# A change to a kernel

A Trainium2 kernel in raw Bass. Each change is traced through the code before it is run; then its result is given, and at the end why.

## The inputs

From the reference program:

~~~python
kernel_name = 'mk_conv_attn_hybrid_d2_conv_nchw256_r2_5ba38e'
~~~

The reference program's inputs, by name, type and shape:

~~~text
x: float32 [2, 128, 32, 32]
L0_conv_wq: float32 [128, 128]
L0_conv_bq: float32 [128]
L0_conv_wk: float32 [128, 128]
L0_conv_bk: float32 [128]
L0_conv_wv: float32 [128, 128]
L0_conv_bv: float32 [128]
L0_conv_gamma: float32 [128]
L0_conv_beta: float32 [128]
L1_attn_Wqkv: float32 [128, 3072]
L1_attn_bqkv: float32 [3072]
L1_attn_W0: float32 [1024, 128]
L1_attn_b0: float32 [128]
L1_ffn_Wr: float32 [128, 8]
L1_ffn_br: float32 [8]
L1_ffn_W1: float32 [8, 128, 256]
L1_ffn_b1: float32 [8, 256]
L1_ffn_W2: float32 [8, 256, 128]
L1_ffn_b2: float32 [8, 128]
L1_ffn_gamma: float32 [128]
L1_ffn_beta: float32 [128]
~~~

## The kernel

This version passes the check below. Parts that the changes do not touch are left out, as marked.

~~~python
from contextlib import ExitStack
import concourse.bass as bass
from concourse import mybir
F32 = mybir.dt.float32
BF16 = mybir.dt.bfloat16
F32R = mybir.dt.float32r
U32 = mybir.dt.uint32
ALU = mybir.AluOpType
ACT = mybir.ActivationFunctionType
AX_X = mybir.AxisListType.X
P = 128
NEG = -1.0e30
BIG = 3.0e38
BAND_KEYS = 362
def build(nc, t):
    x_in, out = t["x"], t["out"]
    B, C, H, W = x_in.shape
    HW = H * W
    N = B * HW
    assert C == P and W == 32 and B == 2
    GN_SIZE = C // 32
    BAND = BAND_KEYS
    KEYS = 3 * P
    BLOCKS = HW // P
    RUN = 16
    LINES = HW // RUN
    SHEARED = HW + RUN * RUN
    BUFS = 4
    D = C
    HEADS = t["L1_attn_Wqkv"].shape[1] // (3 * D)
    GROUP_AT = [0]
    for r in range(3):
        GROUP_AT.append(GROUP_AT[-1] + (HW - r + 2) // 3)
    SCORE_SCALE = float(D) ** -0.5
    TILES = HW // P
    PER_IMAGE = TILES
    E = t["L1_ffn_Wr"].shape[1]
    FF = t["L1_ffn_W1"].shape[2]
    FC = FF // P
    TOPK = 2
    CAPACITY = float(-(-N * 1.25 // E))
    def segments(section, image):
        first_row = (2 * section + image) * HW
        pieces = []
        for r in range(3):
            lo, hi = GROUP_AT[r], GROUP_AT[r + 1]
            cuts = [lo] + [c for c in (512,) if lo < c < hi] + [hi]
            for a, b in zip(cuts, cuts[1:]):
                pieces.append((a, b - a, (first_row + r) % 3, (first_row + r) // 3 + a - lo))
        return pieces
    def groups(section, image):
        first_row = (2 * section + image) * HW
        return [(GROUP_AT[r], GROUP_AT[r + 1], (first_row + r) % 3, (first_row + r) // 3) for r in range(3)]
    ctx = ExitStack()
    with ctx:
        def sb(name, shape, dt=F32):
            return ctx.enter_context(nc.sbuf_tensor(name, shape, dt))
        def sem(name):
            return ctx.enter_context(nc.semaphore(name))
        ps = ctx.enter_context(nc.psum_tensor("ps", [P, 8 * 512], F32))
        def bank(n, lo=0, hi=512, rows=P):
            return ps[0:rows, n * 512 + lo:n * 512 + hi]
        def slot(n, lo=0, hi=1024):
            return ps[:, n * 1024 + lo:n * 1024 + hi]
# ... lines 65 to 75 left out
        NVEC = 8
        NROWS = NVEC + E * FC + E
        NCOLS = NROWS + 3 * HEADS
        cols = sb("cols", [P, NCOLS])
        VEC = {n: cols[:, i:i + 1] for i, n in enumerate(
# ... lines 81 to 86 left out
        bqkv_q = sb("bqkv_q", [P, 3, HEADS])
        w0 = sb("w0", [P, HEADS, D])
        w1 = sb("w1", [P, E, FF])
        w2 = sb("w2", [P, E, FC, D])
# ... lines 91 to 95 left out
        with ExitStack() as conv_only:
            conv_k_hi, conv_k_lo = (
                conv_only.enter_context(nc.sbuf_tensor(n, [P, 2, HW], F32R)) for n in ("conv_k_hi", "conv_k_lo"))
# ... lines 99 to 105 left out
        ROWS = N // P
# ... lines 107 to 113 left out
        with ExitStack() as early:
            probs = early.enter_context(nc.sbuf_tensor("probs", [P, BUFS, KEYS], F32))
            probsT = early.enter_context(nc.sbuf_tensor("probsT", [P, BUFS, KEYS], F32))
            conv_q_hi = early.enter_context(nc.sbuf_tensor("conv_q_hi", [P, N], F32R))
            conv_q_lo = early.enter_context(nc.sbuf_tensor("conv_q_lo", [P, N], F32R))
        with ExitStack() as middle:
            kT_hi, kT_lo, qT_hi, qT_lo = (
                middle.enter_context(nc.sbuf_tensor(n, [P, 2, HW], F32R)) for n in ("kT_hi", "kT_lo", "qT_hi", "qT_lo"))
        with ExitStack() as values_phase:
            t1, _, xs = (values_phase.enter_context(nc.sbuf_tensor(n, shape, F32)) for n, shape in (
# ... lines 124 to 134 left out
        with ExitStack() as key_input:
            xk = key_input.enter_context(nc.sbuf_tensor("xk", [P, 2, HW], F32))
        fold = sb("fold", [P, HEADS, 3, D])
        with ExitStack() as conv_mask:
            band = conv_mask.enter_context(nc.sbuf_tensor("band_sb", [P, PER_IMAGE, BAND], BF16))
# ... lines 140 to 158 left out
        FOLD_BANKS = 3 * HEADS // 4
        FOLD_AT = (5, 7, 6, 5, 7, 6)
        def wvT(n):
            place = xv[:, :, :].rearrange("p b n -> p (b n)") if n < 4 else \
                vtok[:, :, :, :].rearrange("p b n c -> p (b n c)")[:, 0:N]
            return place[:, n % 4 * 512:(n % 4 + 1) * 512]
        def wvT_block(n):
            return wvT(n // 4)[:, n % 4 * D:(n % 4 + 1) * D]
# ... lines 167 to 178 left out
        x_in_sem = sem("x_landed")
        mask_in = sem("mask_landed")
        conv_w_in, cols_in, wqkv_in, w0_in, ffn_in = (sem(n) for n in (
            "conv_w_landed", "cols_landed", "wqkv_landed", "w0_landed", "ffn_landed"))
        out_sem = sem("out_stored")
# ... lines 184 to 187 left out
        ws_ready = [sem(f"ws_ready{b}") for b in range(2)]
        cb_ps, cb_sb = (sem(n) for n in ("cb_ps", "cb_sb"))
        k_ps, k_sb, k_lo_sb, q_ps, q_sb, q_lo_sb, v_ps, v_sb = (sem(n) for n in (
            "k_ps", "k_sb", "k_lo_sb", "q_ps", "q_sb", "q_lo_sb", "v_ps", "v_sb"))
# ... lines 192 to 199 left out
        def ln_sems(k):
            return {n: sem(f"ln{k}_{n}") for n in (
                "mean", "centred", "square", "var", "sqrt", "rstd", "spread", "out")}
        LN = [ln_sems(k) for k in range(3)]
# ... lines 204 to 220 left out
        LN_PARTS = [((0, 1, 2, 3),), ((0, 1, 2, 3),), ((0, 1, 2), (3,))]
        CONV_TILES = N // P
        LAG_T, LAG_V = 2, 3
        CONV_STEPS = CONV_TILES + LAG_V
        CHUNKS = HW // 512
        def score_bank(n):
            return n % 3
        def out_bank(n):
            return 3 + n % 3
        def conv_at(step, lag):
            return step - lag if 0 <= step - lag < CONV_TILES else None
        def of_chunk(c):
            return c // CHUNKS, c % CHUNKS * 512
        def shift_at(b, j):
            return bank((j - 1) % 3, 0, 1) if b == 0 else bank(4, j, j + 1)
        FIRST_JOBS = (("k", 0), ("q", 0), ("k", 1))
        STEP_JOB = {0: ("v", 0), 1: ("q", 1), 2: ("v", 1), 4: ("k", 2), 5: ("q", 2), 6: ("k", 3), 7: ("v", 2),
                    9: ("q", 3), 10: ("v", 3)}
        STEP_OF = {job: s for s, job in STEP_JOB.items()}
        JOB_BANK = dict(zip(FIRST_JOBS, (6, 7, 5))) | {job: 6 + n % 2 for n, job in enumerate(STEP_JOB.values())}
        PREVIOUS_IN_BANK = dict(zip(STEP_JOB.values(), FIRST_JOBS[:2] + tuple(STEP_JOB.values())))
        def sheared(b, i):
            start = conv_e[:, b, i * P:i * P + P]
            return bass.AP(tensor=start.tensor, offset=start.offset,
                           ap=[list(start.ap[0]), [RUN, P // RUN], [RUN + 1, RUN]])
        THIRDS = ((0, 22, 0), (22, 43, 2), (43, 64, 1))
        def in_loop(eng, first, end, body, *tail):
            for i in range(first):
                body(i)
            with eng.Fori(first, end) as i:
                body(i)
            for i in tail:
                body(i)
        def at_head(h):
            return slice(h, h + 1) if isinstance(h, int) else bass.ds(h, 1)
        def head_jobs(last, keys_at, queries_at):
            jobs = []
            for b in range(2):
                name, image = (("", 1), ("next ", 0))[b]
                for n in range(TILES):
                    for kind, at in (("keys", keys_at), ("queries", queries_at)):
                        if n == at and not (b and last):
                            jobs.append((name + kind, image, 0))
                    jobs.append(("score", b, n))
            return jobs
        def tensor_jobs(last):
            return head_jobs(last, 1, 1)
        def scalar_jobs(last):
            return head_jobs(last, 0, 1)
        def vector_jobs(last):
            return head_jobs(last, 1, 1)
        PRE = 2
        PER_HEAD = 2 * TILES + 4
        SLOTS = 4
        block = ctx.enter_context(nc.Block())
        @block.sync
        def _(sp):
            for b in range(2):
                sp.dma_start(xq[:, b * HW:(b + 1) * HW], t["x_queries"][:, b, :]).then_inc(xq_in[b], 16)
                sp.dma_start(xk[:, b, :], t["x_keys"][:, b, :]).then_inc(xk_in[b], 16)
            sp.wait_ge(xq_in[1], 16)
            sp.dma_start(wqkv[:, :, :, :],
                         t["L1_attn_Wqkv"].rearrange("c (j d h) -> c j d h", j=3, h=HEADS)).then_inc(wqkv_in, 16)
            sp.dma_start(x[:, :].rearrange("p (b n) -> p b n", b=2), x_in.rearrange("b c h w -> c b (h w)"))\
                .then_inc(x_in_sem, 16)
            sp.dma_start(w1[:, :, :], t["L1_ffn_W1"].rearrange("e c f -> c e f")).then_inc(ffn_in, 16)
            sp.dma_start(w2[:, :, :, :],
                         t["L1_ffn_W2"].rearrange("e (g f) c -> f e g c", f=P)).then_inc(ffn_in, 16)
            sp.dma_start(wr[:, :], t["L1_ffn_Wr"]).then_inc(ffn_in, 16)
            sp.dma_start(br[:, :], t["L1_ffn_br"].rearrange("(a e) -> a e", a=1)).then_inc(ffn_in, 16)
            of = out.rearrange("b c h w -> c b (h w)")
            for n in range(4):
                sp.wait_ge(out_ready, n + 1)
                b, half = n // 2, n % 2
                sp.dma_start(of[:, b, half * 512:(half + 1) * 512],
                             conv_o[:, n * 512:(n + 1) * 512]).then_inc(out_sem, 16)
            sp.wait_ge(out_sem, 64)
        @block.gpsimd
        def _(pool):
            g = nc.gpsimd
            count = [0]
            def step(inst):
                inst.then_inc(pool_step, 1)
                count[0] += 1
                pool.wait_ge(pool_step, count[0])
            g.memset(norm_eps[:, :], 1e-5).then_inc(norm_consts, 1)
            step(g.memset(ident[:, :], 0.0))
            g.affine_select(out=ident[:, :], in_=ident[:, :], compare_op=ALU.not_equal, fill=1.0, base=0,
                            pattern=[[-1, P]], channel_multiplier=1).then_inc(ident_made, 1)
            pool.wait_ge(ident_made, 1)
            g.tensor_copy(ident_b[:, :], ident[:, :]).then_inc(consts, 1)
            g.memset(ones[:, :], 1.0).then_inc(consts, 1)
            g.memset(mean_w[:, :], 1.0 / C).then_inc(consts, 1)
            gv = group_w[:, :].rearrange("p (g k) -> p g k", k=GN_SIZE)
            step(g.memset(group_w[:, :], 1.0 / GN_SIZE))
            step(g.affine_select(out=gv, in_=gv, compare_op=ALU.is_ge, fill=0.0, base=0,
                                 pattern=[[-GN_SIZE, C // GN_SIZE], [0, GN_SIZE]], channel_multiplier=1))
            step(g.affine_select(out=gv, in_=gv, compare_op=ALU.is_ge, fill=0.0, base=GN_SIZE - 1,
                                 pattern=[[GN_SIZE, C // GN_SIZE], [0, GN_SIZE]], channel_multiplier=-1))
            g.tensor_tensor(apart_w[:, :], ident[:, :], group_w[:, :], ALU.subtract).then_inc(consts, 1)
            step(g.memset(mean_window[:, :], 0.0))
            g.memset(mean_window[:, ROWS - 1:ROWS], 1.0 / C).then_inc(norm_consts, 1)
            step(g.memset(row_sel[:, :, :], 0.0))
            g.affine_select(out=row_sel[:, :, :], in_=row_sel[:, :, :], compare_op=ALU.not_equal, fill=1.0,
                            base=0, pattern=[[-1, ROWS], [0, P]], channel_multiplier=1).then_inc(norm_consts, 1)
            step(g.memset(head_sel[:, :, :], 0.0))
            for part in range(3):
                inst = g.affine_select(out=head_sel[:, :, :], in_=head_sel[:, :, :], compare_op=ALU.not_equal,
                                       fill=1.0, base=-part * HEADS, pattern=[[-1, HEADS], [0, P]],
                                       channel_multiplier=1)
                if part < 2:
                    step(inst)
# ... lines 333 to 346 left out
            def stage(h):
                src = wqkv[:, :, :, at_head(h)].rearrange("p j d o -> p j (d o)")
                g.tensor_copy(w_head[:, 0, :, :], src).then_inc(staged, 1)
                g.tensor_tensor(w_head[:, 1, :, :], src, score_scale[:, 0:1].broadcast_to([P, 3 * D])
                                .rearrange("p (j d) -> p j d", j=3), ALU.mult).then_inc(staged, 1)
# ... lines 352 to 359 left out
            def queries_remainder(b, count):
                pool.wait_ge(q_full, count * 3 + 3)
                g.tensor_tensor(qT_lo[:, b, :], queries_full, qT_hi[:, b, :].bitcast(F32), ALU.subtract)\
                    .then_inc(q_split, 1)
# ... lines 364 to 367 left out
                    if b == 0:
                        queries_remainder(1, h * 2 + 1)
                        if last:
                            for image in range(2):
                                for lo, hi, _, tok in groups(2, image):
                                    g.tensor_copy(xv[:, image, lo:hi], xn[:, tok:tok + hi - lo])\
                                        .then_inc(xv_ready, 1)
                        else:
                            pool.wait_ge(job_ps, PRE + h * PER_HEAD + tensor_jobs(False).index(("queries", 1, 0)) + 1)
                            stage(h + 1)
                    elif not last:
                        queries_remainder(0, h * 2 + 2)
                    pool.wait_ge(tile_maxed, h * (4 * TILES) + (b + 1) * 2 * TILES)
                    g.tensor_copy(diag_all[:, bass.ds(h * (2 * TILES) + b * TILES, TILES)], diag8[:, b, :])\
                        .then_inc(diag_saved, 1)
            in_loop(pool, 1, HEADS - 1, head, HEADS - 1)
            def stage_values(h2):
                for p in range(2):
                    if not (isinstance(h2, int) and h2 == 0):
                        pool.wait_ge(xs_used[1], h2 * 2 + p - 1)
                    pair = h2 * 2 + p
                    g.tensor_copy(sel_h[:, p, :], head_sel[:, at_head(pair), :].rearrange("p o m -> p (o m)"))\
                        .then_inc(v_staged[p], 1)
                    g.tensor_copy(fold_h[:, p, :, :], fold[:, at_head(pair), :, :]
                                  .rearrange("p o j d -> p (o j) d")).then_inc(v_staged[p], 1)
            in_loop(pool, 1, HEADS // 2, stage_values)
            for c in range(4):
                pool.wait_ge(xn_hi_ready, c + 1)
                at = slice(c * 512, (c + 1) * 512)
                g.tensor_tensor(xn_lo[:, at], xn[:, at], xn_hi[:, at].bitcast(F32), ALU.subtract)\
                    .then_inc(xn_lo_ready, 1)
            pool.wait_ge(idx_ready, 2)
            pool.wait_ge(xs_used[1], HEADS)
            for b in range(2):
                for k in range(TOPK):
                    n = b * TOPK + k
                    e = pool.value_load(top_i[0:1, b, k:k + 1], min_val=0, max_val=E - 1)
                    chosen = w1[:, bass.ds(e, 1), :].rearrange("p o f -> p (o f)")
                    g.tensor_copy(w1_hi[:, b, k, :], chosen).then_inc(w1_ready, 1)
                    pool.wait_ge(w1_ready, 2 * n + 1)
                    g.tensor_tensor(w1_lo[:, b, k, :], chosen, w1_hi[:, b, k, :].bitcast(F32), ALU.subtract)\
                        .then_inc(w1_ready, 1)
        @block.scalar
        def _(act):
            a = nc.scalar
            act.dma_start(conv_wT[:, :, :], t["conv_wT"]).then_inc(conv_w_in, 16)
            act.dma_start(cols[:, :], t["columns"]).then_inc(cols_in, 16)
            act.dma_start(band[:, :, :], t["band"]).then_inc(mask_in, 16)
            act.wait_ge(mask_in, 16)
            act.dma_start(w0[:, :, :], t["L1_attn_W0"].rearrange("(d h) c -> d h c", h=HEADS)).then_inc(w0_in, 16)
            probes = [0]
            def load_table(function):
                n = probes[0]
                probes[0] += 1
                a.activation(table_probe[:, n:n + 1], ones[:, 0:1], function)
            act.wait_ge(consts, 2)
            load_table(ACT.Sqrt)
            def group_root(b):
                act.wait_ge(gn_apart, b + 1)
                a.activation(st[:, 16 + b:17 + b], bank(5 - 2 * b, 1, 2), ACT.Square).then_inc(gn_square, 1)
                act.wait_ge(gn_var, b + 1)
                a.activation(st[:, 20 + b:21 + b], bank(3 + b, 2, 3), ACT.Sqrt, bias=norm_eps[:, :])\
                    .then_inc(gn_root, 1)
            act.wait_ge(norm_consts, 1)
            group_root(0)
            group_root(1)
            load_table(ACT.Exp)
            def take_keys(c):
                b, lo = of_chunk(c)
                act.wait_ge(k_ps, c + 1)
                a.activation(conv_k_hi[:, b, lo:lo + 512], bank(JOB_BANK["k", c]), ACT.Identity,
                             bias=conv_b[:, 1, b:b + 1]).then_inc(k_sb, 1)
            def take_queries(c):
                act.wait_ge(q_ps, c + 1)
                a.activation(conv_q_hi[:, c * 512:(c + 1) * 512], bank(JOB_BANK["q", c]), ACT.Identity,
                             bias=conv_b[:, 0, c // 2:c // 2 + 1]).then_inc(q_sb, 1)
            def take_job(kind, c):
                if kind == "k":
                    take_keys(c)
                elif kind == "q":
                    take_queries(c)
            act.wait_ge(cb_sb, 3)
            for kind, c in FIRST_JOBS:
                take_job(kind, c)
            for s in range(CONV_STEPS):
                n = conv_at(s, LAG_T)
                if n is not None:
                    act.wait_ge(ct_ps, n + 1)
                    a.copy(probsT[:, n % BUFS, :], bank(out_bank(n), 0, KEYS)).then_inc(ct_sb, 1)
                n = conv_at(s, 0)
                if n is not None:
                    act.wait_ge(cm_sb, n + 1)
                    a.activation(probs[:, n % BUFS, 0:BAND], probs[:, n % BUFS, 0:BAND], ACT.Exp,
                                 bias=negmax[:, n % BUFS:n % BUFS + 1], scale=-1.0,
                                 accum_out=psums[:, n % BUFS:n % BUFS + 1]).then_inc(ce_sb, 1)
                n = conv_at(s, LAG_V)
                if n is not None:
                    b, i = n // PER_IMAGE, n % PER_IMAGE
                    act.wait_ge(co_ps, n + 1)
                    if n == 0:
                        act.wait_ge(zeroed, 2)
                    a.activation(sheared(b, i), bank(out_bank(n), KEYS, 512).rearrange("p (j r) -> p j r", r=RUN),
                                 ACT.Identity, bias=conv_b[:, 2, b:b + 1]).then_inc(cx_sb, 1)
                if s in STEP_JOB:
                    if STEP_JOB[s] == ("k", CHUNKS):
                        act.wait_ge(cb_sb, 6)
                    take_job(*STEP_JOB[s])
            load_table(ACT.Sqrt)
            def take_transposed(first, end):
                for n in range(first, end):
                    act.wait_ge(f_T_ps, n + 1)
                    a.copy(wvT(n), bank(n)).then_inc(f_T_sb, 1)
            def take_folded(first, end):
                for n in range(first, end):
                    act.wait_ge(f_m_ps, n + 1)
                    a.copy(fold_flat[:, n * 512:(n + 1) * 512], bank(FOLD_AT[n])).then_inc(f_m_sb, 1)
            take_transposed(0, 2)
            act.wait_ge(bn_eps, 1)
            a.activation(st[:, 26:27], st[:, 26:27], ACT.Sqrt).then_inc(bn_root, 1)
            take_transposed(2, 4)
            act.wait_ge(bn_aff, 1)
            act.wait_ge(folded, 2)
            for b in range(2):
                for lo, hi, _ in THIRDS:
                    a.activation(conv_e[:, b, lo * RUN:hi * RUN], conv_e[:, b, lo * RUN:hi * RUN], ACT.Relu,
                                 scale=st[:, 30:31], bias=st[:, 31:32]).then_inc(bn_relu, 1)
            take_transposed(4, FOLD_BANKS)
            def squares_of(k):
                for c in range(4):
                    act.wait_ge(LN[k]["centred"], c + 1)
                    a.activation(squares[:, c * 512:(c + 1) * 512], centred[:, c * 512:(c + 1) * 512],
                                 ACT.Square).then_inc(LN[k]["square"], 1)
            def root(k, n, var_bank):
                act.wait_ge(LN[k]["var"], n + 1)
                a.activation(rstd[:, n, :], bank(var_bank, 0, P, rows=ROWS), ACT.Sqrt, bias=norm_eps[0:ROWS, :])\
                    .then_inc(LN[k]["sqrt"], 1)
            squares_of(0)
            take_folded(0, 2)
            act.wait_ge(norm_consts, 3)
            root(0, 0, 4)
            load_table(ACT.Exp)
            take_folded(2, FOLD_BANKS)
            act.wait_ge(bq_ready, 1)
            def evacuate(kind, b, h, s, count):
                section = 1 if "keys" in kind else 0
                dst, bias = (kT_hi, bqkv) if section else (qT_hi, bqkv_q)
                if section == 0 and not (isinstance(count, int) and count == 0):
                    act.wait_ge(q_split, count)
                for lo, hi, j, _ in groups(section, b):
                    a.activation(dst[:, b, lo:hi], slot(s, lo, hi), ACT.Identity, bias=bias[:, j, at_head(h)])\
                        .then_inc(hi_ready, 1)
                if section == 0:
                    for lo, hi, j, _ in groups(section, b):
                        a.activation(queries_full[:, lo:hi], slot(s, lo, hi), ACT.Identity,
                                     bias=bias[:, j, at_head(h)]).then_inc(q_full, 1)
# ... lines 523 to 525 left out
            def head(h):
                last = isinstance(h, int) and h == HEADS - 1
                scores = 0
                for kind, b, tile in scalar_jobs(last):
                    n = tensor_jobs(last).index((kind, b, tile))
                    s = (PRE + n) % SLOTS
                    if kind == "score":
# ... lines 533 to 536 left out
                        if not (isinstance(h, int) and h == 0 and scores <= 2):
                            act.wait_ge(exp_done, h * (2 * TILES) + scores - 2)
                        a.activation(exps[:, scores % 2, :], slot(s), ACT.Exp, bias=nmax_all[:, at],
                                     accum_out=sum_all[:, at]).then_inc(exp_done, 1)
                    else:
# ... lines 542 to 544 left out
            act.wait_ge(a_sum, 1)
            a.activation(a_all[:, :], a_rest[:, :], ACT.Exp).then_inc(a_exp, 1)
            for b in range(2):
                act.wait_ge(aT_ps, b + 1)
                a.copy(aT[:, b, :], bank(6 + b, rows=9 * HEADS).bitcast(BF16)[:, 0:HW]).then_inc(aT_sb, 1)
            load_table(ACT.Sqrt)
            squares_of(1)
            root(1, 0, 0)
            load_table(ACT.Exp)
            act.wait_ge(t1_ready, 6)
            a.activation(x1[:, :], t1[:, :], ACT.Identity, bias=VEC["L1_ffn_beta"]).then_inc(t1_beta, 1)
# ... lines 556 to 558 left out
            for n, (src, e_at, col) in enumerate((
                    (bank(2, 0, 2 * E).rearrange("p (b e) -> p b e", b=2), 2, 0), (rt[:, 5, :, :], 6, 3))):
                act.wait_ge(r_in, n + 1)
                for b in range(2):
                    a.activation(rt[:, e_at, b, :], src[:, b, :], ACT.Exp, bias=rs_[:, col, b:b + 1],
                                 accum_out=rs_[:, col + 1, b:b + 1]).then_inc(r_exp, 1)
            act.wait_ge(r_in, 3)
            a.activation(rs_[:, 8, :], rs_[:, 7, :], ACT.Exp).then_inc(r_exp, 1)
            load_table(ACT.Gelu)
            def gelu(n):
                b, k = n // 4, n % 2
# ... lines 570 to 581 left out
            def square(c):
                act.wait_ge(LN[2]["centred"], c + 1)
                a.activation(squares[:, c * 512:(c + 1) * 512], centred[:, c * 512:(c + 1) * 512],
                             ACT.Square).then_inc(LN[2]["square"], 1)
            for n in range(8):
                gelu(n)
                if n in (5, 7):
                    square((n - 5) // 2)
            load_table(ACT.Sqrt)
            square(2)
            root(2, 0, 0)
            square(3)
            root(2, 1, 6)
        @block.tensor
        def _(pe):
            mm = nc.tensor.matmul
            pe.wait_ge(ident_made, 1)
            pe.wait_ge(consts, 4)
            def group_apart(b):
                pe.wait_ge(gn_stats, b + 1)
                mm(bank(5 - 2 * b, 1, 2), apart_w[:, :], st[:, 4 + 2 * b:5 + 2 * b], start=True, stop=True)
                mm(bank(5 - 2 * b, 0, 1), group_w[:, :], st[:, 4 + 2 * b:5 + 2 * b], start=True, stop=True)
                mm(bank(3 + b, 2, 3), group_w[:, :], st[:, 5 + 2 * b:6 + 2 * b], start=True, stop=False)\
                    .then_inc(gn_apart, 1)
            def group_variance(b):
                pe.wait_ge(gn_square, b + 1)
                mm(bank(3 + b, 2, 3), group_w[:, :], st[:, 16 + b:17 + b], start=False, stop=True)\
                    .then_inc(gn_var, 1)
            def mean_shift(b, j):
                mm(shift_at(b, j), conv_ws[:, b, j, :], st[:, 18 + b:19 + b],
                   start=True, stop=True).then_inc(cb_ps, 1)
            group_apart(0)
            group_variance(0)
            pe.wait_ge(conv_w_in, 16)
            def project_job(kind, c):
                to = JOB_BANK[kind, c]
                if kind == "v":
                    b, lo = of_chunk(c)
                    for k in range(4):
                        last = mm(bank(to, k * P, (k + 1) * P), xk[:, b, lo + k * P:lo + (k + 1) * P],
                                  conv_ws[:, b, 2, :], start=True, stop=True)
                    last.then_inc(v_ps, 1)
                elif kind == "k":
                    b, lo = of_chunk(c)
                    mm(bank(to), conv_ws[:, b, 1, :], xk[:, b, lo:lo + 512], start=True, stop=True)\
                        .then_inc(k_ps, 1)
                else:
                    mm(bank(to), conv_ws[:, c // 2, 0, :], xq[:, c * 512:(c + 1) * 512], start=True, stop=True)\
                        .then_inc(q_ps, 1)
            def taken(kind, c):
                pe.wait_ge({"k": k_lo_sb, "q": q_lo_sb, "v": v_sb}[kind], c + 1)
            pe.wait_ge(ws_ready[0], 1)
            mean_shift(0, 1)
            pe.wait_ge(xk_in[0], 16)
            project_job("k", 0)
            pe.wait_ge(ws_ready[0], 2)
            mean_shift(0, 0)
            project_job("q", 0)
            project_job("k", 1)
            pe.wait_ge(ws_ready[0], 3)
            mean_shift(0, 2)
            group_apart(1)
            group_variance(1)
            def step_job(s):
                if s not in STEP_JOB:
                    return
                taken(*PREVIOUS_IN_BANK[STEP_JOB[s]])
                if STEP_JOB[s] == ("k", CHUNKS):
                    pe.wait_ge(ws_ready[1], 2)
                    pe.wait_ge(xk_in[1], 16)
                    pe.wait_ge(xq_in[1], 16)
                project_job(*STEP_JOB[s])
            pe.wait_ge(mask_in, 16)
            pe.wait_ge(zeroed, 1)
            for s in range(CONV_STEPS):
                n = conv_at(s, 0)
                if n is not None:
                    b, i = n // PER_IMAGE, n % PER_IMAGE
                    taken("k", CHUNKS * b + min((i * P + BAND - 1) // 512, CHUNKS - 1))
                    taken("q", CHUNKS * b + i // 4)
                    if n >= 3:
                        pe.wait_ge(cm_sb, n - 2)
                    q_at = slice(n * P, (n + 1) * P)
                    first, split = i * P, min(BAND, HW - i * P)
                    mm(bank(score_bank(n), 0, BAND), ident_b[:, :], band[:, i, :], start=True, stop=False,
                       skip_group_check=True)
                    for queries, keys in ((conv_q_hi, conv_k_hi), (conv_q_hi, conv_k_lo), (conv_q_lo, conv_k_hi)):
                        for lo, hi, key in ((0, split, first), (split, BAND, 0)):
                            if lo < hi:
                                last = mm(bank(score_bank(n), lo, hi), queries[:, q_at],
                                          keys[:, b, key:key + hi - lo], start=False,
                                          stop=queries is conv_q_lo, skip_group_check=True)
                    last.then_inc(cs_ps, 1)
                n = conv_at(s, LAG_T)
                if n is not None:
                    if n >= 3:
                        pe.wait_ge(cx_sb, n - 2)
                    if n == 0:
                        pe.wait_ge(cb_sb, 3)
                    if n == 1:
                        pe.wait_ge(cb_sb, 6)
                    if n == 2:
                        taken("k", 1)
                    pe.wait_ge(cn_sb, n + 1)
                    for k in range(3):
                        last = nc.tensor.transpose(bank(out_bank(n), k * P, (k + 1) * P),
                                                   probs[:, n % BUFS, k * P:(k + 1) * P], ident[:, :])
                    last.then_inc(ct_ps, 1)
                n = conv_at(s, LAG_V)
                if n is not None:
                    b, i = n // PER_IMAGE, n % PER_IMAGE
                    taken("v", CHUNKS * b + min((i + 2) // 4, CHUNKS - 1))
                    pe.wait_ge(ct_sb, n + 1)
                    for k in range(3):
                        last = mm(bank(out_bank(n), KEYS, 512), vtok[:, b, (i + k) % BLOCKS, :],
                                  probsT[:, n % BUFS, k * P:(k + 1) * P], start=(k == 0), stop=(k == 2))
                    last.then_inc(co_ps, 1)
                step_job(s)
                if s == 0:
                    pe.wait_ge(ws_ready[1], 2)
                    for j in (1, 0, 2):
                        mean_shift(1, j)
            pe.wait_ge(wqkv_in, 16)
            pe.wait_ge(cx_sb, N // P)
            for n in range(3 * HEADS):
                last = nc.tensor.transpose(bank(n // 4, n % 4 * D, (n % 4 + 1) * D), wqkv[:, n % 3, :, n // 3],
                                           ident[:, :])
                if n % 4 == 3:
                    last.then_inc(f_T_ps, 1)
            pe.wait_ge(w0_in, 16)
            for h in range(HEADS):
                last = mm(bank(6, 3 * h, 3 * h + 3), w0[:, h, :], bqkv[:, :, h], start=True, stop=True)
            last.then_inc(vb_ps, 1)
            def fold_products(n):
                if n == 2:
                    pe.wait_ge(vb_sb, 1)
                elif n > 2:
                    pe.wait_ge(f_m_sb, n - 2)
                for m in range(4 * n, 4 * n + 4):
                    last = mm(bank(FOLD_AT[n], m % 4 * D, (m % 4 + 1) * D), wvT_block(m), w0[:, m // 3, :],
                              start=True, stop=True)
                last.then_inc(f_m_ps, 1)
            def channel_means(k, c, source, name, n):
                mm(bank(n), mean_w[:, :], source[:, c * 512:(c + 1) * 512], start=True, stop=True)\
                    .then_inc(LN[k][name], 1)
            def variances(k, part, n, c):
                chunks = LN_PARTS[k][part]
                pe.wait_ge(LN[k]["square"], c + 1)
                for i in range(4 * c, 4 * c + 4):
                    last = mm(bank(n, 0, P, rows=ROWS), mean_window[:, ROWS - 1 - i:2 * ROWS - 1 - i],
                              squares[:, i * P:(i + 1) * P], start=i == 4 * chunks[0],
                              stop=i == 4 * chunks[-1] + 3)
                if c == chunks[-1]:
                    last.then_inc(LN[k]["var"], 1)
            def spread(k, c, n):
                part = [c in chunks for chunks in LN_PARTS[k]].index(True)
                pe.wait_ge(LN[k]["rstd"], part + 1)
                for i in range(4 * c, 4 * c + 4):
                    last = mm(bank(n, i % 4 * P, (i % 4 + 1) * P), row_sel[:, i, :], rstd[:, part, :],
                              start=True, stop=True)
                last.then_inc(LN[k]["spread"], 1)
# ... lines 743 to 766 left out
            def project(kind, b, s):
                section = 1 if "keys" in kind else 0
                for at, n, j, tok in segments(section, b):
                    last = mm(slot(s, at, at + n), w_head[:, 1 - section, j, :], xn[:, tok:tok + n], start=True, stop=True)
                last.then_inc(job_ps, 1)
# ... lines 772 to 826 left out
            def broadcast(h, p, b):
                if not (isinstance(h, int) and h == 0):
                    pe.wait_ge(xs_sb[b], h)
                for half in range(2):
                    last = mm(slot(2 + b, half * 512, (half + 1) * 512), sel_h[:, p, :],
                              aT[:, b, half * 512:(half + 1) * 512], start=True, stop=True)
                last.then_inc(ab_ps[b], 1)
            def value_products(h, p, b):
                pe.wait_ge(xs_sb[b], h + 1)
                for at, n, j, _ in segments(2, b):
                    last = mm(slot(b, at, at + n), fold_h[:, p, j, :], xs[:, b, at:at + n],
                              start=False, stop=False, skip_group_check=True)
                last.then_inc(xs_used[b], 1)
            def values(h2):
                for p in range(2):
                    h = h2 * 2 + p
                    pe.wait_ge(v_staged[p], h2 * 2 + 2)
                    broadcast(h, p, 0)
                    if not (isinstance(h, int) and h == 0):
                        value_products(h - 1, 1 - p, 1)
                    broadcast(h, p, 1)
                    value_products(h, p, 0)
# ... lines 849 to 894 left out
            def last_means(c):
                pe.wait_ge(u_ready, c + 1)
                if c >= 2:
                    pe.wait_ge(LN[2]["centred"], c - 1)
                channel_means(2, c, tokens_out, "mean", 6 + c % 2)
# ... lines 900 to 908 left out
                    variances(2, 0, 0, 0)
                    variances(2, 0, 0, 1)
            variances(2, 0, 0, 2)
            last_means(3)
            for c in range(3):
                spread(2, c, 1 + c)
            pe.wait_ge(u_ready, 4)
            variances(2, 1, 6, 3)
            spread(2, 3, 4)
        @block.vector
        def _(dve):
            v = nc.vector
            count = [0]
            def step(inst):
                inst.then_inc(dve_step, 1)
                count[0] += 1
                dve.wait_ge(dve_step, count[0])
            def image_stats(b):
                dve.wait_ge(xq_in[b], 16)
                for half in range(2):
                    at = b * HW + half * 512
                    v.bn_stats(bn6[:, 2 * b + half, :], xq[:, at:at + 512]).then_inc(dve_step, 1)
                count[0] += 2
                dve.wait_ge(dve_step, count[0])
                v.bn_aggr(st[:, 4 + 2 * b:6 + 2 * b], bn6[:, 2 * b:2 * b + 2, :]).then_inc(gn_stats, 1)
            def image_rstd(b):
                dve.wait_ge(gn_var, b + 1)
                v.tensor_copy(st[:, 18 + b:19 + b], bank(5 - 2 * b, 0, 1)).then_inc(gn_rstd, 1)
                dve.wait_ge(gn_root, b + 1)
                v.reciprocal(st[:, 22 + b:23 + b], st[:, 20 + b:21 + b]).then_inc(gn_rstd, 1)
            def shift_bias(b, j):
                dve.wait_ge(cb_ps, (1, 0, 2).index(j) + 1 if b == 0 else 6)
                if j == 0:
                    inst = v.tensor_scalar(conv_b[:, 0, b:b + 1], shift_at(b, 0), VEC["L0_conv_bq"], -1.0,
                                           ALU.add, ALU.mult)
                else:
                    inst = v.tensor_scalar(conv_b[:, j, b:b + 1], shift_at(b, j), -1.0,
                                           VEC[("L0_conv_bq", "L0_conv_bk", "L0_conv_bv")[j]], ALU.mult, ALU.add)
                inst.then_inc(cb_sb, 1)
            image_stats(0)
            image_rstd(0)
            dve.wait_ge(gn_rstd, 2)
            dve.wait_ge(conv_w_in, 16)
            for j, sign in ((1, 1.0), (0, -1.0), (2, 1.0)):
                v.tensor_scalar(conv_ws[:, 0, j, :], conv_wT[:, j, :], st[:, 22:23], sign, ALU.mult, ALU.mult)\
                    .then_inc(ws_ready[0], 1)
            dve.wait_ge(cols_in, 16)
            shift_bias(0, 1)
            shift_bias(0, 0)
            image_stats(1)
            shift_bias(0, 2)
            image_rstd(1)
            dve.wait_ge(cb_sb, 3)
            def keys_lo(c):
                b, lo = of_chunk(c)
                dve.wait_ge(k_sb, c + 1)
                at = slice(lo, lo + 512)
                v.scalar_tensor_tensor(conv_k_lo[:, b, at], bank(JOB_BANK["k", c]),
                                       conv_b[:, 1, b:b + 1], conv_k_hi[:, b, at].bitcast(F32),
                                       ALU.add, ALU.subtract).then_inc(k_lo_sb, 1)
            def queries_lo(c):
                dve.wait_ge(q_sb, c + 1)
                at = slice(c * 512, (c + 1) * 512)
                v.scalar_tensor_tensor(conv_q_lo[:, at], bank(JOB_BANK["q", c]), conv_b[:, 0, c // 2:c // 2 + 1],
                                       conv_q_hi[:, at].bitcast(F32), ALU.add, ALU.subtract).then_inc(q_lo_sb, 1)
            def values_of(c):
                b, lo = c // CHUNKS, c % CHUNKS * 4
                dve.wait_ge(v_ps, c + 1)
                v.tensor_copy(vtok[:, b, lo:lo + 4, :].rearrange("p n c -> p (n c)"), bank(JOB_BANK["v", c]))\
                    .then_inc(v_sb, 1)
            take_job = {"k": keys_lo, "q": queries_lo, "v": values_of}
            stats = [0]
            def channel_stats(b, lo, hi, tiles):
                dve.wait_ge(cx_sb, tiles)
                v.bn_stats(bn6[:, stats[0], :], conv_e[:, b, lo:hi]).then_inc(dve_step, 1)
                stats[0] += 1
                count[0] += 1
            def fold_sheared(b):
                dve.wait_ge(cx_sb, (b + 1) * PER_IMAGE)
                v.tensor_tensor(conv_e[:, b, 0:SHEARED - HW], conv_e[:, b, 0:SHEARED - HW], conv_e[:, b, HW:SHEARED],
                                ALU.add).then_inc(folded, 1)
                dve.wait_ge(folded, b + 1)
            for kind, c in FIRST_JOBS:
                take_job[kind](c)
            for s in range(CONV_STEPS):
                n = conv_at(s, 0)
                if n is not None:
                    w = n % BUFS
                    if n >= BUFS:
                        dve.wait_ge(ct_ps, n - BUFS + 1)
                    dve.wait_ge(cs_ps, n + 1)
                    tgt = bank(score_bank(n), 0, BAND)
                    v.tensor_scalar(probs[:, w, 0:BAND], tgt, 0.0, -NEG, ALU.is_equal, ALU.mult).then_inc(cg_sb, 1)
                    dve.wait_ge(cg_sb, n + 1)
                    v.tensor_tensor_reduce(out=probs[:, w, 0:BAND], in0=tgt, in1=probs[:, w, 0:BAND],
                                           scale=1.0, scalar=BIG, op0=ALU.add, op1=ALU.min,
                                           accum_out=negmax[:, w:w + 1]).then_inc(cm_sb, 1)
                n = conv_at(s, 1)
                if n is not None:
                    w = n % BUFS
                    dve.wait_ge(ce_sb, n + 1)
                    v.reciprocal(precip[:, w:w + 1], psums[:, w:w + 1]).then_inc(cr_sb, 1)
                    dve.wait_ge(cr_sb, n + 1)
                    v.tensor_scalar(probs[:, w, 0:BAND], probs[:, w, 0:BAND], precip[:, w:w + 1], None, ALU.mult)\
                        .then_inc(cn_sb, 1)
                if s == 1:
                    for j in (1, 0, 2):
                        shift_bias(1, j)
                    dve.wait_ge(cb_sb, 6)
                if s - 1 in STEP_JOB:
                    take_job[STEP_JOB[s - 1][0]](STEP_JOB[s - 1][1])
                if s == PER_IMAGE + LAG_V:
                    fold_sheared(0)
                    channel_stats(0, 0, 512, PER_IMAGE)
                    channel_stats(0, 512, HW, PER_IMAGE)
            channel_stats(1, 256, 768, 14)
            channel_stats(1, 768, 896, 15)
            channel_stats(1, 896, HW, 16)
            fold_sheared(1)
            channel_stats(1, 0, 256, 16)
            dve.wait_ge(dve_step, count[0])
            step(v.bn_aggr(st[:, 24:26], bn6[:, :, :]))
            v.tensor_scalar(st[:, 26:27], st[:, 25:26], 1e-5, None, ALU.add).then_inc(bn_eps, 1)
            dve.wait_ge(bn_root, 1)
            step(v.reciprocal(st[:, 26:27], st[:, 26:27]))
            step(v.tensor_tensor(st[:, 30:31], st[:, 26:27], VEC["L0_conv_gamma"], ALU.mult))
            step(v.tensor_tensor(st[:, 27:28], st[:, 24:25], st[:, 30:31], ALU.mult))
            v.tensor_tensor(st[:, 31:32], VEC["L0_conv_beta"], st[:, 27:28], ALU.subtract).then_inc(bn_aff, 1)
            dve.wait_ge(vb_ps, 1)
            v.tensor_copy(vb[:, :, :], bank(6, 0, 3 * HEADS).rearrange("p (h j) -> p j h", j=3)).then_inc(vb_sb, 1)
            dve.wait_ge(x_in_sem, 16)
            for b in range(2):
                for n, (lo, hi, first) in enumerate(THIRDS):
                    x_at, x1_at = (whole[:, b * HW:(b + 1) * HW].rearrange("p (j r) -> p j r", r=RUN)[:, first::3, :]
                                   for whole in (x, x1))
                    dve.wait_ge(bn_relu, 3 * b + n + 1)
                    v.tensor_tensor(x1_at, x_at,
                                    conv_e[:, b, lo * RUN:hi * RUN].rearrange("p (j r) -> p j r", r=RUN),
                                    ALU.add).then_inc(x1_ready, 1)
            def centre(k, c, source, n):
                dve.wait_ge(LN[k]["mean"], c + 1)
                v.tensor_tensor(centred[:, c * 512:(c + 1) * 512], source[:, c * 512:(c + 1) * 512], bank(n),
                                ALU.subtract).then_inc(LN[k]["centred"], 1)
            def reciprocals(k, n):
                dve.wait_ge(LN[k]["sqrt"], n + 1)
                v.reciprocal(rstd[:, n, :], rstd[:, n, :]).then_inc(LN[k]["rstd"], 1)
            def normalise(k, c, spread_bank, out_to, sums=None):
                dve.wait_ge(LN[k]["spread"], c + 1)
                at = slice(c * 512, (c + 1) * 512)
                if sums is None:
                    inst = v.tensor_tensor(out_to[:, at], centred[:, at], bank(spread_bank), ALU.mult)
                else:
                    inst = v.tensor_tensor_reduce(out=out_to[:, at], in0=bank(spread_bank), in1=centred[:, at],
                                                  scale=1.0, scalar=0.0, op0=ALU.mult, op1=ALU.add, accum_out=sums)
                inst.then_inc(LN[k]["out"], 1)
# ... lines 1064 to 1071 left out
            def keys_remainder(b, h, s, count):
                dve.wait_ge(hi_ready, 6 if isinstance(count, int) and count == 0 else count * 6 + 3)
                for lo, hi, j, _ in groups(1, b):
                    inst = v.scalar_tensor_tensor(kT_lo[:, b, lo:hi], slot(s, lo, hi), bqkv[:, j, at_head(h)],
                                                  kT_hi[:, b, lo:hi].bitcast(F32), ALU.add, ALU.subtract)
                inst.then_inc(k_split, 1)
# ... lines 1078 to 1109 left out
            def by_tile(tile):
                return tile[:, :].rearrange("p (h n) -> p n h", h=HEADS)
            def part(n, source):
                v.tensor_copy(a3[:, :, :, n, :],
                              source[:, :].rearrange("p (h n o) -> p n o h", h=HEADS, o=1)
                              .broadcast_to([P, 2 * TILES, 3, HEADS])).then_inc(a3_ready, 1)
                dve.wait_ge(a3_ready, n + 1)
# ... lines 1117 to 1122 left out
            def scale_tokens(h):
                for b in range(2):
                    dve.wait_ge(ab_ps[b], h + 1)
                    if not (isinstance(h, int) and h == 0):
                        dve.wait_ge(xs_used[b], h)
                    v.tensor_tensor(xs[:, b, :], xv[:, b, :], slot(2 + b), ALU.mult).then_inc(xs_sb[b], 1)
# ... lines 1129 to 1139 left out
            def chunk_mean(c):
                dve.wait_ge(LN[1]["out"], c + 1)
                v.tensor_scalar(mbb[:, c, :], ones[:, :], mb[:, c:c + 1], 1.0 / HW, ALU.mult, ALU.mult)\
                    .then_inc(mb_ready, 1)
# ... lines 1144 to 1149 left out
            def softmax_input(src, col):
                v.tensor_reduce(rs_[:, col, :], src, AX_X, ALU.max, negate=True).then_inc(r_in, 1)
            def softmax_output(n, e_at, out_at, col):
                dve.wait_ge(r_exp, n)
                step(v.reciprocal(rs_[:, col + 1, :], rs_[:, col, :]))
                for b in range(2):
                    v.tensor_scalar(rt[:, out_at, b, :], rt[:, e_at, b, :], rs_[:, col + 1, b:b + 1], None,
                                    ALU.mult).then_inc(dve_step, 1)
                count[0] += 2
                dve.wait_ge(dve_step, count[0])
# ... lines 1160 to 1202 left out
            def finish(c):
                dve.wait_ge(LN[2]["out"], c + 1)
                v.scalar_tensor_tensor(conv_o[:, c * 512:(c + 1) * 512], centred[:, c * 512:(c + 1) * 512],
                                       VEC["L1_ffn_gamma"], x1[:, c * 512:(c + 1) * 512], ALU.mult, ALU.add)\
                    .then_inc(out_ready, 1)
            def hidden_remainder(n):
                for f in range(FC):
                    dve.wait_ge(h_sb, 2 * n + f + 1)
                    if n >= 2:
                        dve.wait_ge(y_ps, n - 1)
                    v.tensor_tensor(hid_lo[:, n % 2, f, :], hid[:, n % 2, f, :], hid_hi[:, n % 2, f, :].bitcast(F32),
                                    ALU.subtract).then_inc(h_lo, 1)
            def residual(c):
                dve.wait_ge(y_ps, 2 * c + 2)
                v.scalar_tensor_tensor(tokens_out[:, c * 512:(c + 1) * 512], bank(4 + c % 2),
                                       b2sum[:, c // 2:c // 2 + 1], xn[:, c * 512:(c + 1) * 512], ALU.add, ALU.add)\
                    .then_inc(u_ready, 1)
# ... lines 1220 to 1238 left out
_INS = ["x", "L0_conv_wq", "L0_conv_bq", "L0_conv_wk", "L0_conv_bk", "L0_conv_wv", "L0_conv_bv",
        "L0_conv_gamma", "L0_conv_beta", "L1_attn_Wqkv", "L1_attn_bqkv", "L1_attn_W0", "L1_attn_b0",
        "L1_ffn_Wr", "L1_ffn_br", "L1_ffn_W1", "L1_ffn_b1", "L1_ffn_W2", "L1_ffn_b2",
        "L1_ffn_gamma", "L1_ffn_beta"]
def kernel(**inputs):
# ... lines 1244 to 1249 left out
    for name in _INS:
        a = np.ascontiguousarray(inputs[name])
        arrays[f"in_{name}"] = a
        tensors[name] = nc.dram_tensor(f"in_{name}", a.shape, mybir.dt.from_np(a.dtype), kind="ExternalInput").ap()
    tensors["out"] = nc.dram_tensor("out_0", inputs["x"].shape, F32, kind="ExternalOutput").ap()
# ... lines 1255 to 1282 left out
    for name, a in layouts.items():
        arrays[f"laid_{name}"] = np.ascontiguousarray(a)
        tensors[name] = nc.dram_tensor(f"laid_{name}", a.shape, mybir.dt.from_np(a.dtype), kind="ExternalInput").ap()
# ... lines 1286 to 1289 left out
~~~

## The check

Each version is built for the chip and then run in the instruction-level simulator with its race detector on. The run must end, and the outputs must be finite and agree with the reference within bounds. A version can fail by a data race, a semaphore race, a deadlock, NaN or inf, wrong values, a read of memory that it has not written, or a refusal by the build. The simulator fills memory that was never written with NaN and refuses most reads of bytes that still belong to an earlier tile.

## Change 1, to the kernel above

~~~diff
--- before.py
+++ after.py
@@ -281,6 +281,7 @@
             sp.wait_ge(xq_in[1], 16)
             sp.dma_start(wqkv[:, :, :, :],
                          t["L1_attn_Wqkv"].rearrange("c (j d h) -> c j d h", j=3, h=HEADS)).then_inc(wqkv_in, 16)
+            sp.dma_start(w0[:, :, :], t["L1_attn_W0"].rearrange("(d h) c -> d h c", h=HEADS)).then_inc(w0_in, 16)
             sp.dma_start(x[:, :].rearrange("p (b n) -> p b n", b=2), x_in.rearrange("b c h w -> c b (h w)"))\
                 .then_inc(x_in_sem, 16)
             sp.dma_start(w1[:, :, :], t["L1_ffn_W1"].rearrange("e c f -> c e f")).then_inc(ffn_in, 16)
@@ -413,8 +414,6 @@
             act.dma_start(conv_wT[:, :, :], t["conv_wT"]).then_inc(conv_w_in, 16)
             act.dma_start(cols[:, :], t["columns"]).then_inc(cols_in, 16)
             act.dma_start(band[:, :, :], t["band"]).then_inc(mask_in, 16)
-            act.wait_ge(mask_in, 16)
-            act.dma_start(w0[:, :, :], t["L1_attn_W0"].rearrange("(d h) c -> d h c", h=HEADS)).then_inc(w0_in, 16)
             probes = [0]
             def load_table(function):
                 n = probes[0]
@@ -422,16 +421,16 @@
                 a.activation(table_probe[:, n:n + 1], ones[:, 0:1], function)
             act.wait_ge(consts, 2)
             load_table(ACT.Sqrt)
-            def group_root(b):
+            def group_square(b):
                 act.wait_ge(gn_apart, b + 1)
                 a.activation(st[:, 16 + b:17 + b], bank(5 - 2 * b, 1, 2), ACT.Square).then_inc(gn_square, 1)
+            def group_root(b):
                 act.wait_ge(gn_var, b + 1)
                 a.activation(st[:, 20 + b:21 + b], bank(3 + b, 2, 3), ACT.Sqrt, bias=norm_eps[:, :])\
                     .then_inc(gn_root, 1)
             act.wait_ge(norm_consts, 1)
+            group_square(0)
             group_root(0)
-            group_root(1)
-            load_table(ACT.Exp)
             def take_keys(c):
                 b, lo = of_chunk(c)
                 act.wait_ge(k_ps, c + 1)
@@ -446,9 +445,14 @@
                     take_keys(c)
                 elif kind == "q":
                     take_queries(c)
-            act.wait_ge(cb_sb, 3)
-            for kind, c in FIRST_JOBS:
-                take_job(kind, c)
+            act.wait_ge(cb_sb, 1)
+            take_keys(0)
+            group_square(1)
+            act.wait_ge(cb_sb, 2)
+            take_queries(0)
+            group_root(1)
+            load_table(ACT.Exp)
+            take_keys(1)
             for s in range(CONV_STEPS):
                 n = conv_at(s, LAG_T)
                 if n is not None:
@@ -465,6 +469,7 @@
                     b, i = n // PER_IMAGE, n % PER_IMAGE
                     act.wait_ge(co_ps, n + 1)
                     if n == 0:
+                        act.wait_ge(cb_sb, 3)
                         act.wait_ge(zeroed, 2)
                     a.activation(sheared(b, i), bank(out_bank(n), KEYS, 512).rearrange("p (j r) -> p j r", r=RUN),
                                  ACT.Identity, bias=conv_b[:, 2, b:b + 1]).then_inc(cx_sb, 1)
@@ -637,11 +642,11 @@
             pe.wait_ge(ws_ready[0], 2)
             mean_shift(0, 0)
             project_job("q", 0)
+            group_apart(1)
             project_job("k", 1)
+            group_variance(1)
             pe.wait_ge(ws_ready[0], 3)
             mean_shift(0, 2)
-            group_apart(1)
-            group_variance(1)
             def step_job(s):
                 if s not in STEP_JOB:
                     return
@@ -659,6 +664,8 @@
                     b, i = n // PER_IMAGE, n % PER_IMAGE
                     taken("k", CHUNKS * b + min((i * P + BAND - 1) // 512, CHUNKS - 1))
                     taken("q", CHUNKS * b + i // 4)
+                    if n == 1:
+                        pe.wait_ge(cb_sb, 3)
                     if n >= 3:
                         pe.wait_ge(cm_sb, n - 2)
                     q_at = slice(n * P, (n + 1) * P)
@@ -954,11 +961,8 @@
                     .then_inc(ws_ready[0], 1)
             dve.wait_ge(cols_in, 16)
             shift_bias(0, 1)
+            image_stats(1)
             shift_bias(0, 0)
-            image_stats(1)
-            shift_bias(0, 2)
-            image_rstd(1)
-            dve.wait_ge(cb_sb, 3)
             def keys_lo(c):
                 b, lo = of_chunk(c)
                 dve.wait_ge(k_sb, c + 1)
@@ -988,8 +992,11 @@
                 v.tensor_tensor(conv_e[:, b, 0:SHEARED - HW], conv_e[:, b, 0:SHEARED - HW], conv_e[:, b, HW:SHEARED],
                                 ALU.add).then_inc(folded, 1)
                 dve.wait_ge(folded, b + 1)
-            for kind, c in FIRST_JOBS:
-                take_job[kind](c)
+            dve.wait_ge(cb_sb, 2)
+            keys_lo(0)
+            queries_lo(0)
+            image_rstd(1)
+            shift_bias(0, 2)
             for s in range(CONV_STEPS):
                 n = conv_at(s, 0)
                 if n is not None:
@@ -1011,7 +1018,10 @@
                     dve.wait_ge(cr_sb, n + 1)
                     v.tensor_scalar(probs[:, w, 0:BAND], probs[:, w, 0:BAND], precip[:, w:w + 1], None, ALU.mult)\
                         .then_inc(cn_sb, 1)
+                if s == 0:
+                    keys_lo(1)
                 if s == 1:
+                    dve.wait_ge(cb_sb, 3)
                     for j in (1, 0, 2):
                         shift_bias(1, j)
                     dve.wait_ge(cb_sb, 6)
~~~

### Trace

**Step 1. The hunks in order.**
- Sync: the `w0` load is added after `wqkv`, with `w0_in` +16.
- Scalar: the `mask_in` wait and the `w0` load go.
- Scalar: `group_root` splits into `group_square` (PSUM bank `5-2b`) and `group_root` (bank `3+b`). `group_root(1)` and the Exp table load move.
- Scalar: the `cb_sb` 3 wait and the `FIRST_JOBS` loop become `cb_sb` 1, keys 0, square 1, `cb_sb` 2, queries 0, root 1, Exp load, keys 1.
- Scalar: `cb_sb` 3 is added before the first `sheared` write.
- Tensor: `group_apart(1)` moves before `k1`, and `group_variance(1)` goes between `k1` and `mean_shift(0, 2)`.
- Tensor: `cb_sb` 3 is added at `n == 1`.
- Vector: `image_stats(1)` comes before `shift_bias(0, 0)`. Then come `cb_sb` 2, `keys_lo(0)`, `queries_lo(0)`, `image_rstd(1)`, `shift_bias(0, 2)`.
- Vector: `keys_lo(1)` moves to the end of s=0, and `cb_sb` 3 is added at s=1.

**Step 2. The `w0` load.** Could the earlier issue overwrite shared bytes? `w0 = sb("w0", ...)` is entered on the outer `ctx`, not on a closed stack, so no later tensor takes its bytes. `w0_in` is still raised once, by 16. The printed reader waits `pe.wait_ge(w0_in, 16)`. The destination and source patterns are the same as before.

**Step 3. The lost `mask_in` wait on Scalar.** `band` sits on a stack that closes, so later tensors may reuse its bytes. Tensor waits `mask_in` 16 before the scores. Scalar's first instruction in the step loop waits `cm_sb` 1, which follows `cs_ps` 1, so the order still reaches Scalar. Before that, Scalar writes only `st`, `table_probe`, `conv_k_hi` and `conv_q_hi`, all in use alongside `band`.

**Step 4. Bank map.** `shift_at(0, j)`: j=1 is bank 0, j=0 is bank 2, j=2 is bank 1. `shift_at(1, j)` is bank 4. Jobs: k0 in 6, q0 in 7, k1 in 5. Group b=0 uses banks 5 and 3; group b=1 uses bank 3 columns 0 and 1, and bank 4 column 2.

**Step 5. `group_apart(1)` against the readers of bank 3.** Image 0's variance in bank 3 column 2 is read by the Scalar Sqrt. Can the new early write meet that read? Tensor waits `gn_stats` 2. Vector raises it in `image_stats(1)`, after `image_rstd(0)` waited `gn_root` 1, so the read has completed. Bank 4 has no earlier user here.

**Step 6. An open group across `k1`.** `group_apart(1)` leaves bank 4 column 2 with `stop=False`. `project_job("k", 1)` starts a group in bank 5. The Trainium skill's PSUM page confines the clearing of `has_written` to the bank being written, so bank 4 keeps its bit. `group_variance(1)` then adds properly.

**Step 7. `k1` into bank 5.** Old readers: the Scalar Square, covered by `gn_square` 1 in `group_variance(0)`, and the Vector copy of column 0. Vector waits `gn_rstd` 2 before `ws_ready[0]`, which Tensor waits on. Both are closed.

**Step 8. Scalar biases.** Vector's increments of `cb_sb` are j=1, j=0, j=2. `take_keys(0)` reads `conv_b[:, 1, 0]` after 1. `take_queries(0)` reads `conv_b[:, 0, 0]` after 2. `take_keys(1)` uses the first column again. Column j=2 is first read at the `sheared` write, where `act.wait_ge(cb_sb, 3)` now stands. Image 1's columns are covered by `cb_sb` 6 at s=4, before k2 and before tile 8.

**Step 9. Can the head deadlock?**
- Tensor: `mean_shift(0, 1)` (`cb_ps` 1), k0, `ws_ready` 2, `mean_shift(0, 0)` (`cb_ps` 2), q0, then waits `gn_stats` 2.
- Vector: `shift_bias(0, 1)` needs `cb_ps` 1, image 1 statistics need only the DMA, and `shift_bias(0, 0)` needs `cb_ps` 2. All are available.
- Scalar: keys 0 needs `k_ps` 1. Square 1 needs `gn_apart` 2, which Tensor gives before k1.
- Tensor: k1, `gn_square` 2, `gn_var` 2, `ws_ready[0]` 3, `mean_shift(0, 2)` (`cb_ps` 3).
- Vector: `k_sb` 1, `q_sb` 1, `gn_var` 2, then `gn_root` 2. Scalar gives root 1 after queries 0. Then `shift_bias(0, 2)` needs `cb_ps` 3. No cycle is present.

**Step 10. Bank overlap in this stretch.** Scalar's square reads bank 3 after `gn_apart` 2. Vector's copy from bank 3 waits `gn_var` 2, hence after the square. Meanwhile Scalar reads bank 4. Vector's reads of bank 6 and bank 7 follow `k_sb` and `q_sb`. Tensor's bank 1 and bank 0 writes touch none of these.

**Step 11. Scores at n=0, 1, 2.**
- n=0, bank 0: `taken("k", 0)` and `taken("q", 0)` both follow `shift_bias(0, 1)` on Vector, so its bank 0 read is done.
- n=1, bank 1: `(128+361)//512` is 0, so keys give no cover against `shift_bias(0, 2)`. The new `cb_sb` 3 closes it.
- n=2, bank 2: `shift_bias(0, 0)` is done. `(256+361)//512` is 1, requiring `k_lo_sb` 2.

Vector issues `keys_lo(1)` at s=0, and that waits `k_sb` 2 from Scalar's `take_keys(1)`, which precedes its step loop. `keys_lo(1)` is behind only `cs_ps` 1, which n=0 provides without it.

**Step 12. Step jobs.** s=0: v0 in bank 6 after `k_lo_sb` 1, using `conv_ws` slice 2 after `ws_ready[0]` 3. s=1: q1 in bank 7 after `q_lo_sb` 1. s=2: v1 needs `v_sb` 1, which Vector gives at s=1. After s=0 Tensor waits `ws_ready[1]` 2; its producer lies in left-out lines, unchanged. A producer using image 1's reciprocal follows `gn_root` 2, so bank 4 column 2 would have been read. The printed Vector order reaches `image_rstd(1)` without needing a Tensor score.

**Step 13. Out banks.** n=0 uses bank 3: `cb_sb` 3 now comes after `image_rstd(1)`, which covers Vector's copy and, through `gn_var` 2, Scalar's square. n=1 uses bank 4 behind `cb_sb` 6, after all three `shift_bias(1, j)`. n=2 uses bank 5 behind `taken("k", 1)`, so the late `keys_lo(1)` read is finished. Middle and last tiles (n=8, n=15) keep their `cm_sb`, `cx_sb` and `ct_ps` waits unchanged.

**Step 14. Counters and same-engine reads.** Vector's `cb_sb` 2 wait orders `conv_b` before `keys_lo(0)` and `queries_lo(0)`. `image_stats` still adds 2 to `count` and waits. `cb_ps`, `k_sb` and `k_lo_sb` each have a single raising engine in program order, and chunk order 0, 1, 2 is kept. Vector's later `bn6` use is unaffected. Scalar's Identity, Square and Sqrt carry no new operand kinds.

**Step 15. Weighing.** No printed line opens a race, a cycle or an unwritten read. The riskiest new access is the n=1 score write into bank 1 against `shift_bias(0, 2)`, closed by `if n == 1: pe.wait_ge(cb_sb, 3)`. Next is the bank 5 reuse against the late `keys_lo(1)`, closed by `taken("k", 1)`. What remains is the unseen Pool producer of `ws_ready[1]`. The forecast is a pass.

Verdict before the run: it passes the check (chance of passing: 90 in 100).

### Result

The version passed the check. It also gave the right result on a Trainium2 chip.

## Why change 1 passed

A near version failed with a data race:

~~~text
PsumBankConflict: PSUM bank conflict (core 0): PE WRITE(ps) and the earlier DVE READ(ps) both use PSUM bank 1, partitions 0-31, and nothing orders them: the earlier instruction is DVE instruction #18 and engine PE is only synchronized with DVE instructions through #17.
[cut]
~~~

From that version to this one:

~~~diff
--- before.py
+++ after.py
@@ -665,4 +665,6 @@
                     taken("k", CHUNKS * b + min((i * P + BAND - 1) // 512, CHUNKS - 1))
                     taken("q", CHUNKS * b + i // 4)
+                    if n == 1:
+                        pe.wait_ge(cb_sb, 3)
                     if n >= 3:
                         pe.wait_ge(cm_sb, n - 2)
~~~

The easiest place to break is the bank 1 score write. `shift_at(0, 2)` is bank 1 and `score_bank(1)` is bank 1.

In the kernel before the change, Vector ran `shift_bias(0, 2)` and `dve.wait_ge(cb_sb, 3)` before any `keys_lo`, so `taken("k", 0)` covered that read. The change puts `keys_lo(0)` and `queries_lo(0)` ahead of `shift_bias(0, 2)`. For n=1, (128+361)//512 = 0 and 1//4 = 0, so both `taken` waits ask only for count 1 and no longer reach it. The added `if n == 1: pe.wait_ge(cb_sb, 3)` does.

The near version lacks only that line. Counting Vector's printed instructions gives `shift_bias(0, 2)` as #18 and the reciprocal in `image_rstd(1)` as #17. The message names a Vector read #18 in bank 1, with PE ordered only through #17. The PE write is likely the n=1 score matmul, since the message gives no number for it. Order through #17 likely comes from the `ws_ready[1]` wait, whose producer is not printed.

The deciding rule is that two engines' accesses to one bank and quadrant need an order. The message applies it, and the Trainium skill's PSUM page states it. The near version on a chip: not run.

The trace in hindsight. The forecast was right. Step 11 decided it: it computed key chunk 0 for n=1, saw that the keys wait gives no cover against `shift_bias(0, 2)`, and closed it with `cb_sb` 3. The near version's message confirms exactly that pair's Vector side. Step 12 rested on the left-out producer of `ws_ready[1]`; the pass settles for the simulator that it neither deadlocks nor exposes bank 4. The later bank 5 reuse, closed by `taken("k", 1)`, also held. The trace named no second fault.

To carry over. When PSUM reads are moved later past the increments that other waits count, redo each next writer of those banks and check, with the real chunk number, that its wait still reaches the moved read.
